# A change to a kernel

A Trainium2 kernel in raw Bass. Each change is traced through the code before it is run; then its result is given, and at the end why.

## The inputs

From the reference program:

~~~python
kernel_name = 'mk_gnn_resnorm_d4_gnn_r8_b416d5'
~~~

The reference program's inputs, by name, type and shape:

~~~text
x: float32 [6250, 48]
src: int32 [206250]
dst: int32 [206250]
edge_attr_40: float32 [206250, 40]
edge_weight: float32 [206250]
edge_weight1: float32 [206250, 1]
node_type_119: int32 [6250]
node_vec: float32 [6250]
L1_gnn_w_rel1: float32 [48, 48]
L1_gnn_w_root1: float32 [48, 48]
L1_gnn_b1: float32 [48]
L1_gnn_w_rel2: float32 [48, 48]
L1_gnn_w_root2: float32 [48, 48]
L1_gnn_b2: float32 [48]
L2_gnn_W1: float32 [48, 40]
L2_gnn_b1: float32 [48]
L2_gnn_W2: float32 [48, 48]
L2_gnn_b2: float32 [48]
L2_gnn_emb: float32 [119, 32]
L2_gnn_adaptW: float32 [32, 32]
L2_gnn_gamma: float32 [48]
L2_gnn_beta: float32 [48]
L3_gnn_W: float32 [48, 48]
L3_gnn_b: float32 [48]
~~~

## The kernel

This version passes the check below. Parts that the changes do not touch are left out, as marked.

~~~python
from contextlib import ExitStack
import concourse.bass as bass
from concourse import mybir
F32 = mybir.dt.float32
I32 = mybir.dt.int32
U32 = mybir.dt.uint32
BF16 = mybir.dt.bfloat16
F16 = mybir.dt.float16
ALU = mybir.AluOpType
ACT = mybir.ActivationFunctionType
AX = mybir.AxisListType
P = 128
H = 48
N = 6250
NT = -(-N // P)
NP = NT * P
E = 206250
HT = 13
LOOPS = 62
T = 2 * HT * LOOPS
EP = T * P
Q = 124
W = EP // Q
HE = HT * P
NEL = 119
G = 32
R = 40
CUTOFF = 6.0
EPS = 1e-5
BIG = 1e30
NTAB = 5
TROWS = NP + P
UW = H + 1 + G
DW = 10
DH = 64
AR = DH + DW - 1
WN = DW * NT
AB = 4
AW = H + 2
PADN = NP - 1
PT = 7
PC = PT * P
LN3 = 1.0986122886681098
PI = 3.141592653589793
def build(nc, x_n, dst_r, dst_c, src_c, src_f,  e1_r, ew_c, attr_t, z_f, nv_n,
          emb_t, emb, adapt_t, w_rel1, w_root1, b1, w_rel2, w_root2, b2,
          m_w1t, m_b1, m_w2t, m_b2, gamma, beta, w3, b3, out):
    xu_tab = nc.dram_tensor("xu_tab", [NP, UW], F32).ap()
    u_edges = nc.dram_tensor("u_edges", [2 * LOOPS, P, HT * G], F32).ap()
    adj = nc.dram_tensor("adj", [P, (NP + DH) * NT], BF16).ap()
    rel_f = nc.dram_tensor("rel_f", [Q, W], BF16).ap()
    sums = [nc.dram_tensor(f"sums{k}", [TROWS, H + 1], F32).ap() for k in range(NTAB)]
    with ExitStack() as ctx:
        def sb(name, shape, dt=F32):
            return ctx.enter_context(nc.sbuf_tensor(name, shape, dt))
        def sem(name):
            return ctx.enter_context(nc.semaphore(name))
        X = sb("X", [P, NT, H])
        HN = sb("HN", [P, NT, H])
        HMV = sb("HMV", [P, NT + 1, 3, UW], BF16)
        ACC = sb("ACC", [P, NT + 1, AW])
        rel_c = sb("rel_c", [P, T])
        ex_c = sb("ex_c", [P, T])
        cw_c = sb("cw_c", [P, T])
        src_i = sb("src_i", [P, T], I32)
        hoff = sb("hoff", [1, Q], I32)
        coff = sb("coff", [1, Q], I32)
        acol = sb("acol", [1, Q], I32)
        hcol = sb("hcol", [1, Q + 1], I32)
        deg = sb("deg", [P, NT])
        dinv = sb("dinv", [P, NT])
        nv = sb("nv", [P, NT])
        iota_f = sb("iota_f", [P, 2 * P])
        iota_p = sb("iota_p", [P, 2])
        dump_i = sb("dump_i", [P, 1])
        ident = sb("ident", [P, P])
        ident_b = sb("ident_b", [P, P], BF16)
        zero = sb("zero", [P, 512])
        iota_b = sb("iota_b", [P, 2 * P], BF16)
        rank_w = sb("rank_w", [P, 2])
# ... lines 81 to 106 left out
        cscan = sb("cscan", [1, 2, Q])
        cin = sb("cin", [Q, 2])
        base_r = sb("base_r", [Q, 1], I32)
        base_c = sb("base_c", [P, Q], I32)
        rel_r = sb("rel_r", [Q, W], BF16)
        diff = sb("diff", [P, HT])[:, :]
        diff2 = sb("diff2", [P, HT])[:, :]
        ACC_flat = ACC[:, :, :].rearrange("p a b -> p (a b)")
        HMV_flat = HMV[:, :, :, :].rearrange("p a c b -> p (a c b)")
        WORK = 28300
        work = sb("work", [P, WORK])
        def carve(at, rows, *shape):
            n = 1
            for s in shape:
                n *= s
            assert at[0] + n <= WORK, (at[0] + n, WORK)
            v = work[0:rows, at[0]:at[0] + n]
            at[0] += n
            if len(shape) == 2:
                v = v.rearrange("p (a b) -> p a b", b=shape[1])
            if len(shape) == 3:
                v = v.rearrange("p (a b c) -> p a b c", b=shape[1], c=shape[2])
            return v
        ps = ctx.enter_context(nc.psum_tensor("ps", [P, 8 * 512], F32))
# ... lines 131 to 140 left out
        dc_i = carve(a, P, T)
        tmp_c = ACC_flat[:, 0:T]
        ohz = carve(a, NEL, NP)
        z_b = ohz
        xu = carve([NT * G], P, NT, UW)
# ... lines 146 to 154 left out
        gw_p = [carve(a, P, HT, 74).bitcast(BF16) for _ in range(2)]
        fold_s = [carve(a, P, 2, AW) for _ in range(2)]
        win_s = carve(a, P, 2, HT)
        low_s = carve(a, P, 2, HT)
        iota_h = carve(a, P, WN // 2).bitcast(F16)
        win_oh = [carve(a, P, HT, WN // 2).bitcast(BF16) for _ in range(2)]
        low_oh = [carve(a, P, HT, P // 2).bitcast(BF16) for _ in range(2)]
        piece = [carve(a, P, AR * NT // 2 + 1).bitcast(BF16) for _ in range(2)]
        a = [max(a[0], prep_end)]
        win_c = carve(a, P, T)
        low_c = carve(a, P, T)
        toff = carve(a, 1, T).bitcast(I32)
        a = [0]
        attr_s = [carve(a, 2 * R, PC) for _ in range(2)]
        src_b = [carve(a, P, HT, P) for _ in range(2)]
        rel_b = [carve(a, P, HE // 2).bitcast(BF16) for _ in range(2)]
        oh_t = [carve(a, P, 2, HE // 2).bitcast(BF16) for _ in range(2)]
        hwin = [carve(a, P, 3 * UW).bitcast(BF16) for _ in range(2)]
        eq = [carve(a, P, HT, P // 2).bitcast(BF16) for _ in range(2)]
        s1t = [carve(a, 2 * H + 1, PC) for _ in range(2)]
# ... lines 175 to 181 left out
        smm = [carve(a, P, HT, H + 2) for _ in range(2)]
        first = carve(a, P, HT)
        srcf = carve(a, P, HT)
        sidx = [carve(a, P, HT) for _ in range(2)]
# ... lines 186 to 198 left out
        def pair(name):
            return [sem(f"{name}0"), sem(f"{name}1")]
# ... lines 201 to 231 left out
        iota_h_made = sem("iota_h_made")
        stage_step = sem("stage_step")
        win_ready = pair("win_ready")
        win_mm = sem("win_mm")
        win_taken = sem("win_taken")
        cleared = pair("cleared")
        carried = sem("carried")
        adj_stored = sem("adj_stored")
        store_turn = sem("store_turn")
        adj_zeroed = sem("adj_zeroed")
        piece_done = sem("piece_done")
        first_pass_over = sem("first_pass_over")
        block_in = [sem(f"block_in{r}") for r in range(AB)]
        block_used = sem("block_used")
        block_summed = sem("block_summed")
        fold_step = sem("fold_step")
        hwin_made = pair("hwin_made")
        xu_made = sem("xu_made")
        xu_stored = sem("xu_stored")
# ... lines 251 to 270 left out
        for k in range(1):
            passes.append({s: [sem(f"{s}{k}_{h}") for h in range(2)]
                           for s in ("idx_ready", "gathered", "used", "oh_ready")})
        u_free = [sem("u_free0"), sem("u_free1")]
        u_stored = [sem("u_stored0"), sem("u_stored1")]
        e_in = pair("e_in")
        z_mm = sem("z_mm")
# ... lines 278 to 281 left out
        hg_taken = sem("hg_taken")
        eq_made = pair("eq_made")
        gate_mm = pair("gate_mm")
        msg_made = pair("msg_made")
        summed = pair("summed")
        smm_taken = sem("smm_taken")
        sidx_made = pair("sidx_made")
        scattered = [sem(f"scattered{k}") for k in range(NTAB)]
        CH = PC // 2
        N_WTS = 15
        N_PREP = 9
        def wait(eng, s, v):
            if not (isinstance(v, int) and v <= 0):
                eng.wait_ge(s, v)
        def last_messages(eng, g, h):
            wait(eng, msg_made[1 - h], g + h)
        def bc(ap, n):
            return ap.unsqueeze(2).to_broadcast([ap.shape[0], ap.shape[1], n])
        def bm(ap, n):
            return ap.unsqueeze(1).to_broadcast([ap.shape[0], n, ap.shape[1]])
        def scatters_before(s, g):
            k = s % NTAB
            per = len(range(k, 2 * HT, NTAB))
            return g * per + s // NTAB
        def scatters_through(k, h, g):
            per = len(range(k, 2 * HT, NTAB))
            return g * per + len(range(k, (h + 1) * HT, NTAB))
        z_ps = [ps[0:2 * H, 512 * b:512 * b + CH] for b in (3, 7)]
        def ps_run(bank, off, n, w):
            c = 512 * bank + off
            return ps[:, c:c + n * w].rearrange("p (a b) -> p a b", b=w)
# ... lines 313 to 317 left out
        def slot(runs, k):
            for k0, n, v in runs:
                if k0 <= k < k0 + n:
                    return v[:, k - k0, :]
        part_sums = [ps[:, 1024 * h:1024 * (h + 1)].rearrange("p (w c) -> p w c", c=512) for h in range(2)]
        win_ps = [ps[:, 512 * (4 + j):512 * (4 + j) + WN] for j in range(4)]
        uv_ps = ps[:, 0:NT * 2 * G].rearrange("p (i c) -> p i c", c=2 * G)
        conv_ps = [ps[:, 512 * (3 + b):512 * (3 + b) + 10 * H].rearrange("p (a b) -> p a b", b=H) for b in range(5)]
        block = ctx.enter_context(nc.Block())
        @block.sync
        def _(sp):
            for dst, src in ((dr_i.bitcast(I32), dst_r), (e1_s, e1_r), (dc_i.bitcast(I32), dst_c),
                             (base_i.bitcast(I32), dst_c[0:1, :].to_broadcast([P, T])),
                             (src_i[:, :], src_c), (cw_c[:, :], ew_c), (X[:, :, :], x_n), (nv[:, :], nv_n),
                             (z_b.bitcast(I32), z_f.unsqueeze(0).to_broadcast([NEL, NP]))):
                sp.dma_start(dst, src).then_inc(prep_loaded, 16)
            sp.wait_ge(edges_init, 1)
            with nc.allow_non_contiguous_dma(reason="one element per row, once"):
                sp.dma_start(prev_i[1:Q, :], dst_r[0:Q - 1, W - 1:W]).then_inc(edge_ends, 16)
                sp.dma_start(next_i[0:Q - 1, :], dst_r[1:Q, 0:1]).then_inc(edge_ends, 16)
            for dst, src in ((wcat[0:H, 0, :], w_rel1), (wcat[H:2 * H, 0, :], w_root1), (wcat[2 * H:2 * H + 1, 0, :], b1.unsqueeze(0)),
                             (wcat[0:H, 1, :], w_rel2), (wcat[H:2 * H, 1, :], w_root2), (wcat[2 * H:2 * H + 1, 1, :], b2.unsqueeze(0)),
                             (w1t[0:R, 0:H], m_w1t), (w1t[R:2 * R, H:2 * H], m_w1t),
# ... lines 341 to 347 left out
            sp.wait_ge(rel_rows_made, 1)
            sp.dma_start(rel_f, rel_r[:, :]).then_inc(rel_stored, 16)
            sp.wait_ge(zeros_made, 1)
            for k in range(NTAB):
                flat = sums[k].rearrange("(p a) f -> p (a f)", p=P)
                for c in range(5):
                    sp.dma_start(flat[:, c * 490:(c + 1) * 490], zero[:, 0:490]).then_inc(tabs_zeroed, 16)
            sp.wait_ge(xu_made, 1)
            sp.dma_start(xu_tab.rearrange("(i p) f -> p i f", p=P), xu).then_inc(xu_stored, 16)
            tail = range(N * NT, (NP + DH) * NT, 1024)
            for c in tail:
                n = min(1024, (NP + DH) * NT - c)
                sp.dma_start(adj[:, c:c + n], zero[:, :].bitcast(BF16)[:, 0:n]).then_inc(adj_zeroed, 16)
            sp.wait_ge(adj_zeroed, 16 * len(tail))
            sp.sem_inc(u_free[0], 1)
            sp.sem_inc(u_free[1], 1)
            with sp.Fori(0, LOOPS) as g:
                for h in range(2):
                    sp.wait_ge(passes[0]["gathered"][h], (g + 1) * (16 * HT))
                    sp.dma_start(u_edges[bass.ds(g * 2 + h, 1)].rearrange("a p f -> (a p) f").rearrange("p (k f) -> p k f", f=G),
                                 G_ring[:, h, :, H + 1:UW]).then_inc(u_stored[h], 16)
                    c = sp.value_load(hoff[0:1, bass.ds(g * 2 + h, 1)], min_val=0, max_val=(N - 1) * NT)
                    sp.wait_ge(piece_done, g * 2 + (h + 1))
                    sp.sem_inc(store_turn, 1)
                    sp.dma_start(adj[:, bass.ds(c, DH * NT)], piece[h][:, 0:DH * NT]).then_inc(adj_stored, 16)
                    sp.wait_ge(u_stored[h], (g + 1) * 16)
                    sp.sem_inc(u_free[h], 1)
                    sp.wait_ge(adj_stored, (g * 2 + (h + 1)) * 16)
                    sp.sem_inc(store_turn, 1)
            sp.wait_ge(u_stored[0], 16 * LOOPS)
            sp.wait_ge(u_stored[1], 16 * LOOPS)
            def load_blocks(k):
                def load(i, r):
                    use = k * NT + i
                    wait(sp, block_used, use - AB + 1)
                    sp.sem_inc(store_turn, 1)
                    sp.dma_start(blocks[r], adj[:, bass.ds(i * (P * NT), P * NT)].rearrange("p (d a) -> p d a", a=NT)
                                 ).then_inc(block_in[r], 16)
                for i in range(AB):
                    load(i, (k * NT + i) % AB)
                with sp.Fori(1, NT // AB) as s:
                    for r in range(AB):
                        load(s * AB + r, (k * NT + r) % AB)
                for i in range(NT // AB * AB, NT):
                    load(i, (k * NT + i) % AB)
# ... lines 393 to 397 left out
            def edge_loads(g, h):
                n0 = g * (2 * HE) + h * HE
                wait(sp, z_used[h], g)
                wait(sp, eq_made[h], g)
                wait(sp, oht_made[h], g)
                wait(sp, msg_made[h], g)
                sp.dma_start(attr_s[h][0:R, :], attr_t[:, bass.ds(n0, PC)]).then_inc(e_in[h], 16)
                sp.dma_start(attr_s[h][R:2 * R, :], attr_t[:, bass.ds(n0 + (HE - PC), PC)]).then_inc(e_in[h], 16)
                sp.dma_start(src_b[h].rearrange("p a b -> p (a b)").bitcast(I32),
                             src_f[bass.ds(n0, HE)].unsqueeze(0).to_broadcast([P, HE])).then_inc(e_in[h], 16)
                sp.dma_start(rel_b[h], rel_f.rearrange("q w -> (q w)")[bass.ds(n0, HE)].unsqueeze(0).to_broadcast([P, HE])).then_inc(e_in[h], 16)
                sp.dma_start(u_s[h].rearrange("p a b -> p (a b)"),
                             u_edges[bass.ds(g * 2 + h, 1)].rearrange("a p f -> (a p) f")).then_inc(e_in[h], 16)
            edge_loads(0, 0)
            edge_loads(0, 1)
# ... lines 413 to 415 left out
            for k in range(NTAB):
                sp.wait_ge(scattered[k], 16 * scatters_before(k, LOOPS))
            sp.wait_ge(msg_made[1], LOOPS)
            for k in range(NTAB):
                if k >= 2:
                    sp.wait_ge(sums_added, k - 1)
                sp.dma_start(ld[k % 2], sums[k][0:NP, :].rearrange("(i p) f -> p i f", p=P)).then_inc(sums_in[k % 2], 16)
            sp.wait_ge(sums_used, 1)
            load_blocks(2)
# ... lines 425 to 430 left out
        def _(pool):
            nc.gpsimd.iota(iota_i[:, :], [[1, 2 * P]], base=0, channel_multiplier=0).then_inc(consts_made, 1)
            nc.gpsimd.iota(ip_i[:, :], [[P, 2]], base=0, channel_multiplier=1).then_inc(consts_made, 1)
            def gather_pass(k, table, width, stored, value):
                pz = passes[k]
                pool.wait_ge(stored, value)
                with pool.Fori(0, LOOPS) as g:
                    for h in range(2):
                        pool.wait_ge(pz["idx_ready"][h], g + 1)
                        pool.wait_ge(pz["used"][h], g + 1)
                        if k == 0:
                            pool.wait_ge(u_free[h], g + 1)
                        pool.sem_inc(pool_turn, 1)
                        for j in range(HT):
                            pool.indirect_dma_start((G_ring if k == 0 else G_parts)[:, h, j, 0:width], None, table,
                                                    bass.IndirectOffsetOnAxis(ap=idx_st.bitcast(U32)[:, h, j:j + 1], axis=0)
                                                    ).then_inc(pz["gathered"][h], 16)
            gather_pass(0, xu_tab, UW, xu_stored, 16)
            pool.wait_ge(tabs_zeroed, 80 * NTAB)
            def scatter(g):
                for h in range(2):
                    pool.wait_ge(sidx_made[h], g + 1)
                    pool.wait_ge(smm_taken, g * 2 + h + 1)
                    for j in range(HT):
                        s = h * HT + j
                        wait(pool, scattered[s % NTAB], scatters_before(s, g) * 16)
                        pool.sem_inc(pool_turn, 1)
                        pool.indirect_dma_start(sums[s % NTAB], bass.IndirectOffsetOnAxis(ap=sidx[h].bitcast(U32)[:, j:j + 1], axis=0),
                                                smm[h][:, j, 0:H + 1], None, compute_op=ALU.add).then_inc(scattered[s % NTAB], 16)
            scatter(0)
            with pool.Fori(1, LOOPS) as g:
                scatter(g)
        @block.scalar
        def _(act):
            def sqrt_step(n):
                act.wait_ge(sqrt_in, n)
                nc.scalar.activation(st[:, 2, :], st[:, 1, :], ACT.Sqrt).then_inc(sqrt_out, 1)
            def stage(k):
                pz = passes[k]
                def indices(g, h):
                    act.wait_ge(pz["used"][h], g + 1)
                    nc.scalar.copy(idx_st.bitcast(I32)[:, h, :], src_i[:, bass.ds(g * (2 * HT) + h * HT, HT)]).then_inc(pz["idx_ready"][h], 1)
                def columns(g, h):
                    wait(act, win_ready[h], g)
                    nc.scalar.copy(win_s[:, h, :], win_c[:, bass.ds(g * (2 * HT) + h * HT, HT)])
                    nc.scalar.copy(low_s[:, h, :], low_c[:, bass.ds(g * (2 * HT) + h * HT, HT)]).then_inc(stage_step, 1)
                def windows(g, h, first=False):
                    act.wait_ge(cleared[h], g + 1)
                    if not first:
                        c = act.value_load(coff[0:1, bass.ds(g * 2 + h, 1)], min_val=0, max_val=(DH - 1) * NT)
                        nc.scalar.copy(piece[h][:, 0:NT], piece[1 - h][:, bass.ds(c, NT)]).then_inc(carried, 1)
                    else:
                        act.nop().then_inc(carried, 1)
                    for j in range(HT):
                        c = act.value_load(toff[0:1, bass.ds(g * (2 * HT) + (h * HT + j), 1)], min_val=0, max_val=(DH - 1) * NT)
                        act.wait_ge(win_mm, g * (2 * HT) + (h * HT + j + 1))
                        ins = nc.scalar.copy(piece[h][:, bass.ds(c, WN)], win_ps[(h * HT + j) % 4])
                        ins.then_inc(win_taken, 1)
                    act.wait_ge(win_taken, g * (2 * HT) + (h + 1) * HT)
                    act.nop().then_inc(piece_done, 1)
                def both(g, first=False):
                    for h in range(2):
                        indices(g, h)
                        columns(g, h)
                        windows(g, h, first and h == 0)
                both(0, first=True)
                with act.Fori(1, LOOPS) as g:
                    both(g)
            def conv(m, K):
                for b in range(13):
                    n = min(4, NT - 4 * b)
                    act.wait_ge(cat_turned, 13 * m + b + 1)
                    nc.scalar.copy(cat_t[0:K, 4 * b:4 * b + n, :].rearrange("p a b -> p (a b)"),
                                   ps[0:K, 512 * (b % 3):512 * (b % 3) + n * P]).then_inc(cat_taken, 1)
            act.wait_ge(rank_arg, 1)
# ... lines 506 to 519 left out
            act.wait_ge(hmv_made, 1)
            def window(g, h):
                c = act.value_load(hcol[0:1, bass.ds(g * 2 + h, 1)], min_val=0, max_val=(NT - 1) * 3 * UW)
                nc.scalar.copy(hwin[h], HMV_flat[:, bass.ds(c, 6 * UW)]).then_inc(hwin_made[h], 1)
            window(0, 0)
            def take_sums(g, h):
                act.wait_ge(summed[h], g + 1)
                for k in range(NTAB):
                    wait(act, scattered[k], scatters_through(k, h, g - 1) * 16 if not (isinstance(g, int) and g == 0) else 0)
                for i, (k0, n, v) in enumerate(sum_runs):
                    ins = nc.scalar.copy(smm[h][:, k0:k0 + n, :], v)
                ins.then_inc(smm_taken, 1)
            def third(g, first=False):
                for h in range(2):
                    act.wait_ge(picked[h], g + 1)
# ... lines 535 to 538 left out
                    if h == 0:
                        wait(act, picked[1], g)
                    window(g + h, 1 - h)
                    wait(act, gate_mm[h], g)
                    for c in range(2):
                        act.wait_ge(z_mm, g * 4 + (2 * h + c + 1))
# ... lines 545 to 560 left out
        def _(pe):
            pe.wait_ge(wts_loaded, 16 * 21)
            nc.tensor.matmul(ps[0:NEL, 7 * 512:7 * 512 + G], embt[:, :], adt[:, :], start=True, stop=True).then_inc(ev_mm, 1)
            pe.wait_ge(ev_made, 1)
            pe.wait_ge(ohz_made, 1)
# ... lines 566 to 573 left out
            for c in range(2):
                ins = nc.tensor.transpose(ps[0:Q, 7 * 512 + 4 * Q + 4 * c:7 * 512 + 4 * Q + 4 * c + 1], cscan[0:1, c, :], ident[0:1, 0:1])
            ins.then_inc(carry_back, 1)
            pe.wait_ge(exp_made, 1)
            pe.wait_ge(uv_taken, 1)
            for b in range(HT):
                ins = nc.tensor.transpose(ps[:, b * P:b * P + Q], rst_b[:, b * P:(b + 1) * P], ident[0:Q, 0:Q])
            ins.then_inc(ex_turned, 1)
            def first_pass():
                pz = passes[0]
                for h in range(2):
                    pe.sem_inc(pz["used"][h], 1)
                width = 3 * (H + 1) + 1
                def window(g, h, j):
                    n = g * (2 * HT) + (h * HT + j)
                    c = pe.value_load(toff[0:1, bass.ds(n, 1)], min_val=0, max_val=(DH - 1) * NT)
                    if j == 0:
                        pe.wait_ge(win_ready[h], g + 1)
                        pe.wait_ge(carried, g * 2 + (h + 1))
                    o = win_ps[(h * HT + j) % 4]
                    nc.tensor.matmul(o, low_oh[h][:, j, :], win_oh[h][:, j, :], start=True, stop=False)
                    wait(pe, win_taken, n)
                    nc.tensor.matmul(o, ident_b[:, :], piece[h][:, bass.ds(c, WN)], start=False, stop=True).then_inc(win_mm, 1)
                def sums(g, h, first=False):
                    pe.wait_ge(pz["oh_ready"][h], g + 1)
                    pe.wait_ge(pz["gathered"][h], (g + 1) * (16 * HT))
                    for j in range(HT):
                        for w in range(2):
                            ins = nc.tensor.matmul(part_sums[h][:, w, 0:width], oh[:, h * HT + j, w * P:(w + 1) * P],
                                                   gw_p[h][:, j, 0:width], start=(j == 0), stop=(j == HT - 1))
                    ins.then_inc(pz["used"][h], 1)
                    for j in range(HT):
                        window(g, h, j)
                sums(0, 0)
                sums(0, 1)
                with pe.Fori(1, LOOPS) as g:
                    sums(g, 0)
                    sums(g, 1)
            def product(k):
                pe.wait_ge(rows_made, k + 1)
                def block(i, r, turn):
                    n = k * NT + i
                    pe.wait_ge(block_in[r], turn)
                    wait(pe, block_summed, n - AB + 1)
                    for a in range(NT):
                        ins = nc.tensor.matmul(ps[:, 512 * r:512 * r + 3 * H], blocks[r][:, :, a], parts[:, a, :],
                                               start=(a == 0), stop=(a == NT - 1))
                    ins.then_inc(block_used, 1)
                def turn(n):
                    return (n // AB + 1) * 16
# ... lines 624 to 650 left out
            def first_product(g, h):
                pe.wait_ge(e_in[h], (g + 1) * 80)
                last_messages(pe, g, h)
                for c in range(2):
                    ins = nc.tensor.matmul(z_ps[c], w1t[:, :], attr_s[h][:, c * CH:(c + 1) * CH], start=True, stop=True)
                    ins.then_inc(z_mm, 1)
                pe.wait_ge(z_mm, g * 4 + (2 * h + 2))
                pe.nop().then_inc(z_used[h], 1)
            def pick(g, h):
                pe.wait_ge(oht_made[h], g + 1)
                pe.wait_ge(hwin_made[h], g + 1)
                wait(pe, hg_taken, g * 2 + h)
                for j in range(HT):
                    for w in range(2):
                        for part in range(3):
                            ins = nc.tensor.matmul(slot(pick_runs, j), oh_t[h][:, w, j * P:(j + 1) * P],
                                                   hwin[h][:, (3 * w + part) * UW:(3 * w + part + 1) * UW],
                                                   start=(w == 0 and part == 0), stop=(w == 1 and part == 2))
                ins.then_inc(picked[h], 1)
            def combine(g, h):
                pe.wait_ge(msg_made[h], g + 1)
                pe.wait_ge(eq_made[h], g + 1)
                wait(pe, smm_taken, g * 2 + h)
                for j in range(HT):
                    o = slot(sum_runs, j)
                    for part in range(3):
                        nc.tensor.matmul(o[:, 0:H + 1], eq[h][:, j, :], msg_p[h][:, j, part * (H + 1):(part + 1) * (H + 1)],
                                         start=(part == 0), stop=(part == 2))
                    ins = nc.tensor.matmul(o[:, H + 1:H + 2], eq[h][:, j, :], rank_b[:, :], start=True, stop=True)
                ins.then_inc(summed[h], 1)
            def gates(g, h):
                pe.wait_ge(silu_done, g * 4 + (2 * h + 2))
                for q in range(PT):
                    ins = nc.tensor.matmul(gate_pairs[q], s1t[h][:, q * P:(q + 1) * P], w2b[:, :], start=True, stop=True)
                ins.then_inc(gate_mm[h], 1)
            def third(g, first=False):
                for h in range(2):
                    pick(g, h)
                    if h == 1:
                        combine(g, 0)
                    elif not first:
                        combine(g - 1, 1)
                    first_product(g, h)
                    gates(g, h)
# ... lines 695 to 702 left out
        def _(dve):
            V = nc.vector
            n_step = [0]
            def step(ins):
                n_step[0] += 1
                ins.then_inc(dve_step, 1)
                dve.wait_ge(dve_step, n_step[0])
            def tt(o, x, y, op):
                step(V.tensor_tensor(o, x, y, op))
            def ts(o, x, s1, op0, s2=None, op1=None):
                step(V.tensor_scalar(o, x, s1, s2, op0, op1) if op1 is not None else V.tensor_scalar(o, x, s1, None, op0))
            def split(p, v, rest):
                step(V.tensor_copy(p[0], v))
                tt(rest, v, p[0], ALU.subtract)
                step(V.tensor_copy(p[1], rest))
                tt(p[2], rest, p[1], ALU.subtract)
            V.memset(zero[:, :], 0.0).then_inc(zeros_made, 1)
            step(V.memset(HMV[:, NT, :, :], 0.0))
            step(V.memset(w1t[:, :], 0.0))
# ... lines 722 to 728 left out
            step(V.tensor_copy(iota_p[:, :], ip_i[:, :]))
            ts(dump_i[:, :], iota_p[:, 0:1], float(NP), ALU.add)
            ts(ident[:, :], iota_f[:, 0:P], iota_p[:, 0:1], ALU.is_equal)
            step(V.tensor_copy(ident_b[:, :], ident[:, :]))
            step(V.tensor_copy(iota_b[:, :], iota_i[:, :]))
            ts(rank_w[:, 0:1], iota_p[:, 0:1], -LN3, ALU.mult, 63 * LN3, ALU.add)
            V.tensor_scalar(rank_w[:, 1:2], iota_p[:, 0:1], LN3, -63 * LN3, ALU.mult, ALU.add).then_inc(rank_arg, 1)
            dve.wait_ge(rank_made, 1)
# ... lines 737 to 740 left out
            dve.wait_ge(ev_mm, 1)
            V.tensor_copy(ev[:, G:2 * G], ps[0:NEL, 7 * 512:7 * 512 + G]).then_inc(ev_made, 1)
            bi = base_i.bitcast(I32)
            biq = bi.rearrange("p (q k) -> p q k", k=HT)
            ts(hoff[:, :], biq[0:1, :, 0], NT, ALU.mult)
            tt(toff[:, :].rearrange("p (q k) -> p q k", k=HT), biq[0:1, :, :], biq[0:1, :, 0].unsqueeze(2).to_broadcast([1, Q, HT]), ALU.subtract)
            ts(toff[:, :], toff[:, :], NT, ALU.mult)
            step(V.memset(coff[:, :], 0))
            tt(coff[:, 1:Q], hoff[:, 1:Q], hoff[:, 0:Q - 1], ALU.subtract)
            tt(win_c, dc_i.bitcast(I32), bi, ALU.subtract)
            ts(low_c.bitcast(I32), src_i[:, :], 7, ALU.logical_shift_right)
            step(V.scalar_tensor_tensor(out=win_c, in0=win_c, scalar=float(NT), in1=low_c.bitcast(I32), op0=ALU.mult, op1=ALU.add))
            ts(low_c.bitcast(I32), src_i[:, :], P - 1, ALU.bitwise_and)
            step(V.tensor_copy(low_c, low_c.bitcast(I32)))
            ts(base_c[:, :], bi.rearrange("p (q k) -> p q k", k=HT)[:, :, 0], -P, ALU.bitwise_and)
            tt(rel_c[:, :].rearrange("p (q k) -> p q k", k=HT), dc_i.bitcast(I32).rearrange("p (q k) -> p q k", k=HT),
               bc(base_c[:, :], HT), ALU.subtract)
            ts(acol[:, :], base_c[0:1, :], AW / P, ALU.mult)
            step(V.memset(hcol[:, :], 0))
            ts(hcol[:, 0:Q], base_c[0:1, :], 3 * UW / P, ALU.mult)
            dri = dr_i.bitcast(I32)
            ts(base_r[:, :], dri[:, 0:1], -P, ALU.bitwise_and)
            V.tensor_tensor(rel_r[:, :], dri, base_r[:, :].to_broadcast([Q, W]), ALU.subtract).then_inc(rel_rows_made, 1)
            step(V.tensor_copy(dr_f, dri))
            dve.wait_ge(edge_ends, 32)
# ... lines 766 to 768 left out
            tt(rst_b[:, 0:W - 1], dr_f[:, 0:W - 1], dr_f[:, 1:W], ALU.not_equal)
            ts(rst_b[:, 0:W - 1], rst_b[:, 0:W - 1], -BIG, ALU.mult)
            step(V.memset(rst_f, -BIG))
            step(V.tensor_copy(rst_f[:, 1:W], rst_b[:, 0:W - 1]))
# ... lines 773 to 794 left out
            for c, d in ((0, d0), (1, d1)):
                ts(mx_b, dr_f, d, ALU.not_equal, -BIG, ALU.mult)
                step(V.scalar_tensor_tensor(out=mx_f, in0=mx_b, scalar=cin[:, c:c + 1], in1=mx_f, op0=ALU.add, op1=ALU.max))
            V.tensor_tensor(mx_b, e1_s, mx_f, ALU.subtract).then_inc(shifted, 1)
            ts(dc_i.bitcast(I32), cw_c[:, :], 0.5 / CUTOFF, ALU.mult)
            step(V.scalar_tensor_tensor(out=tmp_c, in0=dc_i.bitcast(I32), scalar=-2 * CUTOFF, in1=cw_c[:, :], op0=ALU.mult, op1=ALU.add))
# ... lines 801 to 819 left out
            def scatter_operands(k):
# ... lines 821 to 824 left out
                def fold(g, h):
                    n = (g * 2 + h + n_fold) * 3
                    dve.wait_ge(pz["used"][h], g + 2)
                    c = dve.value_load(acol[0:1, bass.ds(g * 2 + h, 1)], min_val=0, max_val=(NT - 1) * AW)
                    v = part_sums[h][:, :, 0:3 * (H + ns)].rearrange("p w (c f) -> p w f c", c=3)
                    if k == 0:
                        V.tensor_copy(fold_s[h][:, :, H + 1], part_sums[h][:, :, 3 * (H + 1)]).then_inc(fold_step, 1)
                    else:
                        V.engine_nop().then_inc(fold_step, 1)
                    V.tensor_reduce(fold_s[h][:, :, 0:H + ns], v, AX.X, ALU.add).then_inc(fold_step, 1)
                    dve.wait_ge(fold_step, n + 2)
                    V.tensor_tensor(ACC_flat[:, bass.ds(c, 2 * AW)], ACC_flat[:, bass.ds(c, 2 * AW)],
                                    fold_s[h].rearrange("p a b -> p (a b)"), ALU.add).then_inc(fold_step, 1)
                def operands(g, h, first=False):
                    t0 = g * (2 * HT) + h * HT
                    if k == 0:
                        dve.wait_ge(stage_step, g * 2 + (h + 1))
                        wait(dve, win_mm, g * (2 * HT) + (h - 1) * HT)
                        for j in range(HT):
                            V.tensor_scalar(win_oh[h][:, j, :], iota_h, win_s[:, h, j:j + 1], None, ALU.is_equal)
                            ins = V.tensor_scalar(low_oh[h][:, j, :], iota_b[:, 0:P], low_s[:, h, j:j + 1], None, ALU.is_equal)
                        ins.then_inc(win_ready[h], 1)
                        wait(dve, adj_stored, (g * 2 + (h - 1)) * 16)
                        V.memset(piece[h], 0.0).then_inc(cleared[h], 1)
                    dve.wait_ge(pz["used"][h], g + 1)
                    ins = V.tensor_tensor(oh[:, h * HT:(h + 1) * HT, :], bm(iota_b[:, :], HT), bc(rel_c[:, bass.ds(t0, HT)], 2 * P), ALU.is_equal)
                    if k > 0:
                        ins.then_inc(pz["oh_ready"][h], 1)
                    if h == 1:
                        fold(g, 0)
                    elif not first:
                        fold(g - 1, 1)
                    if k == 0:
                        n = g * 2 + h
                        dve.wait_ge(pz["gathered"][h], (g + 1) * (16 * HT))
                        p = [gw_p[h][:, :, c * (H + 1):(c + 1) * (H + 1)] for c in range(3)]
                        V.tensor_tensor(gw[h], G_ring[:, h, :, 0:H + 1], bc(ex_c[:, bass.ds(t0, HT)], H + 1), ALU.mult).then_inc(gw_step, 1)
                        dve.wait_ge(gw_step, n * 4 + 1)
                        V.tensor_copy(p[0], gw[h]).then_inc(gw_step, 1)
                        dve.wait_ge(gw_step, n * 4 + 2)
                        V.tensor_tensor(gw_r, gw[h], p[0], ALU.subtract).then_inc(gw_step, 1)
                        dve.wait_ge(gw_step, n * 4 + 3)
                        V.tensor_copy(p[1], gw_r).then_inc(gw_step, 1)
                        dve.wait_ge(gw_step, n * 4 + 4)
                        V.tensor_tensor(p[2], gw_r, p[1], ALU.subtract).then_inc(pz["oh_ready"][h], 1)
                step(V.memset(ACC[:, :, :], 0.0))
                for c in range(0, WN, P):
                    n = min(P, WN - c)
                    ts(iota_h[:, c:c + n], iota_f[:, 0:n], float(c), ALU.add)
                for h in range(2):
                    step(V.memset(fold_s[h], 0.0))
                    if k == 0:
                        step(V.memset(gw_p[h][:, :, 3 * (H + 1)], 1.0))
                operands(0, 0, first=True)
                operands(0, 1)
                with dve.Fori(1, LOOPS) as g:
                    operands(g, 0)
                    operands(g, 1)
                fold(LOOPS - 1, 1)
                dve.wait_ge(fold_step, folds[0] * 3)
                dve.wait_ge(adj_stored, 16 * 2 * LOOPS)
            def table_rows(v):
                split([parts[:, :, c * H:(c + 1) * H] for c in range(3)], v, tb)
            def take_products(k):
                def take(i, r):
                    n = k * NT + i
                    dve.wait_ge(block_used, n + 1)
                    v = ps[:, 512 * r:512 * r + 3 * H].rearrange("p (c f) -> p f c", c=3)
                    V.tensor_reduce(ACC_flat[:, bass.ds(i * AW, H)], v, AX.X, ALU.add).then_inc(block_summed, 1)
                with dve.Fori(0, NT // AB) as s:
                    for r in range(AB):
                        take(s * AB + r, (k * NT + r) % AB)
                for i in range(NT // AB * AB, NT):
                    take(i, (k * NT + i) % AB)
                dve.wait_ge(block_summed, (k + 1) * NT)
            n_norm = [0]
            def layernorm(v, o, sq, gain=None, shift=None):
                n_norm[0] += 1
                step(V.tensor_reduce(st[:, 0, :], v, AX.X, ALU.add))
                ts(st[:, 0, :], st[:, 0, :], -1.0 / H, ALU.mult)
                tt(v, v, bc(st[:, 0, :], H), ALU.add)
                tt(sq, v, v, ALU.mult)
# ... lines 907 to 926 left out
            layernorm(ta, X[:, :, :], tb)
            dve.wait_ge(u_stored[0], 16 * LOOPS)
            dve.wait_ge(u_stored[1], 16 * LOOPS)
            table_rows(X[:, :, :])
            V.engine_nop().then_inc(rows_made, 1)
            def make_cat(first):
                step(V.tensor_copy(cat[:, :, 0:H], ACC[:, 0:NT, 0:H]))
                step(V.tensor_copy(cat[:, :, H:2 * H], (X if first else HN)[:, :, :]))
                V.memset(cat[:, :, 2 * H:2 * H + 1], 1.0).then_inc(cat_made, 1)
# ... lines 936 to 956 left out
            def own(s, v):
                dve.wait_ge(s, v)
            def turned_one_hots(g, h):
                dve.wait_ge(e_in[h], (g + 1) * 80)
                wait(dve, picked[h], g)
                V.tensor_scalar(oh_t[h][:, 0, :], rel_b[h], iota_p[:, 0:1], None, ALU.is_equal)
                V.tensor_scalar(oh_t[h][:, 1, :], rel_b[h], iota_p[:, 1:2], None, ALU.is_equal).then_inc(oht_made[h], 1)
            def equals(g, h):
                t0 = g * (2 * HT) + h * HT
                dve.wait_ge(e_in[h], (g + 1) * 80)
                wait(dve, summed[h], g)
                V.tensor_tensor(eq[h], src_b[h].bitcast(I32), bc(src_i[:, bass.ds(t0, HT)], P), ALU.is_equal).then_inc(eq_made[h], 1)
            def targets(g, h):
                n = g * 2 + h
                t0 = g * (2 * HT) + h * HT
                dve.wait_ge(smm_taken, n + 1)
                V.tensor_scalar(first, smm[h][:, :, H + 1], rank_c[:, 0:1], 2.0, ALU.mult, ALU.is_gt).then_inc(idx_step, 1)
                V.tensor_copy(srcf, src_i[:, bass.ds(t0, HT)]).then_inc(idx_step, 1)
                own(idx_step, n * 4 + 2)
                V.tensor_scalar(diff, srcf, -1.0, dump_i[:, 0:1], ALU.mult, ALU.add).then_inc(idx_step, 1)
                own(idx_step, n * 4 + 3)
                V.tensor_tensor(diff2, first, diff, ALU.mult).then_inc(idx_step, 1)
                own(idx_step, n * 4 + 4)
                if not (isinstance(g, int) and g == 0):
# ... lines 981 to 983 left out
            def messages(g, h):
# ... lines 985 to 998 left out
                own(msg_step, n * 11 + 7)
                V.tensor_tensor(m[:, :, 0:H], m[:, :, 0:H], bc(cw_c[:, bass.ds(t0, HT)], H), ALU.mult).then_inc(msg_step, 1)
                own(msg_step, n * 11 + 8)
                wait(dve, summed[h], g)
                p = [msg_p[h][:, :, c * (H + 1):(c + 1) * (H + 1)] for c in range(3)]
                V.tensor_copy(p[0], m).then_inc(msg_step, 1)
                own(msg_step, n * 11 + 9)
                V.tensor_tensor(msg_r, m, p[0], ALU.subtract).then_inc(msg_step, 1)
                own(msg_step, n * 11 + 10)
                V.tensor_copy(p[1], msg_r).then_inc(msg_step, 1)
                own(msg_step, n * 11 + 11)
                V.tensor_tensor(p[2], msg_r, p[1], ALU.subtract).then_inc(msg_made[h], 1)
            def third(g, first=False, last=False):
                for h in range(2):
                    if h == 1:
# ... lines 1014 to 1065 left out
_INS = ["x_n", "dst_r", "dst_c", "src_c", "src_f", "e1_r", "ew_c", "attr_t", "z_f", "nv_n",
        "emb_t", "emb", "adapt_t", "w_rel1", "w_root1", "b1", "w_rel2", "w_root2", "b2",
        "m_w1t", "m_b1", "m_w2t", "m_b2", "gamma", "beta", "w3", "b3"]
def kernel(**inputs):
# ... lines 1070 to 1073 left out
    def arr(name):
        return _np.asarray(inputs[name])
    def pad(a, n, fill=0):
        return _np.concatenate([a, _np.full((n - a.shape[0],) + a.shape[1:], fill, a.dtype)])
# ... lines 1078 to 1095 left out
    for name in _INS:
        a = _np.ascontiguousarray(lay[name])
        arrays[f"in_{name}_dram"] = a
        args.append(nc.dram_tensor(f"in_{name}_dram", a.shape, _mybir.dt.from_np(a.dtype), kind="ExternalInput").ap())
    args.append(nc.dram_tensor("out_0_dram", (N, H), _mybir.dt.float32, kind="ExternalOutput").ap())
# ... lines 1101 to 1104 left out
~~~

## The check

Each version is built for the chip and then run in the instruction-level simulator with its race detector on. The run must end, and the outputs must be finite and agree with the reference within bounds. A version can fail by a data race, a semaphore race, a deadlock, NaN or inf, wrong values, a read of memory that it has not written, or a refusal by the build. The simulator fills memory that was never written with NaN and refuses most reads of bytes that still belong to an earlier tile.

## Change 1, to the kernel above

~~~diff
--- before.py
+++ after.py
@@ -62,7 +62,7 @@
         rel_c = sb("rel_c", [P, T])
         ex_c = sb("ex_c", [P, T])
         cw_c = sb("cw_c", [P, T])
-        src_i = sb("src_i", [P, T], I32)
+        src_i = sb("src_i", [P, T + HT], I32)
         hoff = sb("hoff", [1, Q], I32)
         coff = sb("coff", [1, Q], I32)
         acol = sb("acol", [1, Q], I32)
@@ -113,7 +113,7 @@
         diff2 = sb("diff2", [P, HT])[:, :]
         ACC_flat = ACC[:, :, :].rearrange("p a b -> p (a b)")
         HMV_flat = HMV[:, :, :, :].rearrange("p a c b -> p (a c b)")
-        WORK = 28300
+        WORK = 28290
         work = sb("work", [P, WORK])
         def carve(at, rows, *shape):
             n = 1
@@ -161,8 +161,8 @@
         low_oh = [carve(a, P, HT, P // 2).bitcast(BF16) for _ in range(2)]
         piece = [carve(a, P, AR * NT // 2 + 1).bitcast(BF16) for _ in range(2)]
         a = [max(a[0], prep_end)]
-        win_c = carve(a, P, T)
-        low_c = carve(a, P, T)
+        win_c = carve(a, P, T + HT)
+        low_c = carve(a, P, T + HT)
         toff = carve(a, 1, T).bitcast(I32)
         a = [0]
         attr_s = [carve(a, 2 * R, PC) for _ in range(2)]
@@ -238,7 +238,6 @@
         carried = sem("carried")
         adj_stored = sem("adj_stored")
         store_turn = sem("store_turn")
-        adj_zeroed = sem("adj_zeroed")
         piece_done = sem("piece_done")
         first_pass_over = sem("first_pass_over")
         block_in = [sem(f"block_in{r}") for r in range(AB)]
@@ -288,8 +287,7 @@
         sidx_made = pair("sidx_made")
         scattered = [sem(f"scattered{k}") for k in range(NTAB)]
         CH = PC // 2
-        N_WTS = 15
-        N_PREP = 9
+        TAIL = -(-(NP + DH - N) * NT // 1024)
         def wait(eng, s, v):
             if not (isinstance(v, int) and v <= 0):
                 eng.wait_ge(s, v)
@@ -328,7 +326,7 @@
         def _(sp):
             for dst, src in ((dr_i.bitcast(I32), dst_r), (e1_s, e1_r), (dc_i.bitcast(I32), dst_c),
                              (base_i.bitcast(I32), dst_c[0:1, :].to_broadcast([P, T])),
-                             (src_i[:, :], src_c), (cw_c[:, :], ew_c), (X[:, :, :], x_n), (nv[:, :], nv_n),
+                             (src_i[:, 0:T], src_c), (cw_c[:, :], ew_c), (X[:, :, :], x_n), (nv[:, :], nv_n),
                              (z_b.bitcast(I32), z_f.unsqueeze(0).to_broadcast([NEL, NP]))):
                 sp.dma_start(dst, src).then_inc(prep_loaded, 16)
             sp.wait_ge(edges_init, 1)
@@ -354,11 +352,10 @@
                     sp.dma_start(flat[:, c * 490:(c + 1) * 490], zero[:, 0:490]).then_inc(tabs_zeroed, 16)
             sp.wait_ge(xu_made, 1)
             sp.dma_start(xu_tab.rearrange("(i p) f -> p i f", p=P), xu).then_inc(xu_stored, 16)
-            tail = range(N * NT, (NP + DH) * NT, 1024)
-            for c in tail:
+            for k in range(TAIL):
+                c = N * NT + k * 1024
                 n = min(1024, (NP + DH) * NT - c)
-                sp.dma_start(adj[:, c:c + n], zero[:, :].bitcast(BF16)[:, 0:n]).then_inc(adj_zeroed, 16)
-            sp.wait_ge(adj_zeroed, 16 * len(tail))
+                sp.dma_start(adj[:, c:c + n], zero[:, :].bitcast(BF16)[:, 0:n]).then_inc(adj_stored, 16)
             sp.sem_inc(u_free[0], 1)
             sp.sem_inc(u_free[1], 1)
             with sp.Fori(0, LOOPS) as g:
@@ -366,14 +363,14 @@
                     sp.wait_ge(passes[0]["gathered"][h], (g + 1) * (16 * HT))
                     sp.dma_start(u_edges[bass.ds(g * 2 + h, 1)].rearrange("a p f -> (a p) f").rearrange("p (k f) -> p k f", f=G),
                                  G_ring[:, h, :, H + 1:UW]).then_inc(u_stored[h], 16)
+                    sp.wait_ge(u_stored[h], (g + 1) * 16)
+                    sp.sem_inc(u_free[h], 1)
                     c = sp.value_load(hoff[0:1, bass.ds(g * 2 + h, 1)], min_val=0, max_val=(N - 1) * NT)
                     sp.wait_ge(piece_done, g * 2 + (h + 1))
                     sp.sem_inc(store_turn, 1)
+                    sp.wait_ge(adj_stored, g * 32 + (16 * (TAIL + h)))
+                    sp.sem_inc(store_turn, 1)
                     sp.dma_start(adj[:, bass.ds(c, DH * NT)], piece[h][:, 0:DH * NT]).then_inc(adj_stored, 16)
-                    sp.wait_ge(u_stored[h], (g + 1) * 16)
-                    sp.sem_inc(u_free[h], 1)
-                    sp.wait_ge(adj_stored, (g * 2 + (h + 1)) * 16)
-                    sp.sem_inc(store_turn, 1)
             sp.wait_ge(u_stored[0], 16 * LOOPS)
             sp.wait_ge(u_stored[1], 16 * LOOPS)
             def load_blocks(k):
@@ -482,6 +479,9 @@
                     else:
                         act.nop().then_inc(carried, 1)
                     for j in range(HT):
+                        if j == 3:
+                            columns(g + h, 1 - h)
+                            indices(g + h, 1 - h)
                         c = act.value_load(toff[0:1, bass.ds(g * (2 * HT) + (h * HT + j), 1)], min_val=0, max_val=(DH - 1) * NT)
                         act.wait_ge(win_mm, g * (2 * HT) + (h * HT + j + 1))
                         ins = nc.scalar.copy(piece[h][:, bass.ds(c, WN)], win_ps[(h * HT + j) % 4])
@@ -490,9 +490,9 @@
                     act.nop().then_inc(piece_done, 1)
                 def both(g, first=False):
                     for h in range(2):
-                        indices(g, h)
-                        columns(g, h)
                         windows(g, h, first and h == 0)
+                indices(0, 0)
+                columns(0, 0)
                 both(0, first=True)
                 with act.Fori(1, LOOPS) as g:
                     both(g)
@@ -593,8 +593,10 @@
                     o = win_ps[(h * HT + j) % 4]
                     nc.tensor.matmul(o, low_oh[h][:, j, :], win_oh[h][:, j, :], start=True, stop=False)
                     wait(pe, win_taken, n)
-                    nc.tensor.matmul(o, ident_b[:, :], piece[h][:, bass.ds(c, WN)], start=False, stop=True).then_inc(win_mm, 1)
-                def sums(g, h, first=False):
+                    nc.tensor.matmul(o[:, 0:NT], ident_b[:, :], piece[h][:, bass.ds(c, NT)], start=False, stop=True).then_inc(win_mm, 1)
+                def sums(g, h):
+                    for j in range(HT):
+                        window(g, h, j)
                     pe.wait_ge(pz["oh_ready"][h], g + 1)
                     pe.wait_ge(pz["gathered"][h], (g + 1) * (16 * HT))
                     for j in range(HT):
@@ -602,8 +604,6 @@
                             ins = nc.tensor.matmul(part_sums[h][:, w, 0:width], oh[:, h * HT + j, w * P:(w + 1) * P],
                                                    gw_p[h][:, j, 0:width], start=(j == 0), stop=(j == HT - 1))
                     ins.then_inc(pz["used"][h], 1)
-                    for j in range(HT):
-                        window(g, h, j)
                 sums(0, 0)
                 sums(0, 1)
                 with pe.Fori(1, LOOPS) as g:
@@ -747,10 +747,12 @@
             ts(toff[:, :], toff[:, :], NT, ALU.mult)
             step(V.memset(coff[:, :], 0))
             tt(coff[:, 1:Q], hoff[:, 1:Q], hoff[:, 0:Q - 1], ALU.subtract)
-            tt(win_c, dc_i.bitcast(I32), bi, ALU.subtract)
-            ts(low_c.bitcast(I32), src_i[:, :], 7, ALU.logical_shift_right)
-            step(V.scalar_tensor_tensor(out=win_c, in0=win_c, scalar=float(NT), in1=low_c.bitcast(I32), op0=ALU.mult, op1=ALU.add))
-            ts(low_c.bitcast(I32), src_i[:, :], P - 1, ALU.bitwise_and)
+            tt(win_c[:, 0:T], dc_i.bitcast(I32), bi, ALU.subtract)
+            step(V.memset(src_i[:, T:T + HT], 0))
+            step(V.memset(win_c[:, T:T + HT], 0.0))
+            ts(low_c[:, 0:T].bitcast(I32), src_i[:, 0:T], 7, ALU.logical_shift_right)
+            step(V.scalar_tensor_tensor(out=win_c[:, 0:T], in0=win_c[:, 0:T], scalar=float(NT), in1=low_c[:, 0:T].bitcast(I32), op0=ALU.mult, op1=ALU.add))
+            ts(low_c.bitcast(I32), src_i[:, 0:T + HT], P - 1, ALU.bitwise_and)
             step(V.tensor_copy(low_c, low_c.bitcast(I32)))
             ts(base_c[:, :], bi.rearrange("p (q k) -> p q k", k=HT)[:, :, 0], -P, ALU.bitwise_and)
             tt(rel_c[:, :].rearrange("p (q k) -> p q k", k=HT), dc_i.bitcast(I32).rearrange("p (q k) -> p q k", k=HT),
@@ -844,7 +846,8 @@
                             V.tensor_scalar(win_oh[h][:, j, :], iota_h, win_s[:, h, j:j + 1], None, ALU.is_equal)
                             ins = V.tensor_scalar(low_oh[h][:, j, :], iota_b[:, 0:P], low_s[:, h, j:j + 1], None, ALU.is_equal)
                         ins.then_inc(win_ready[h], 1)
-                        wait(dve, adj_stored, (g * 2 + (h - 1)) * 16)
+                        if not isinstance(g, int):
+                            dve.wait_ge(adj_stored, g * 32 + 16 * (TAIL + h - 1))
                         V.memset(piece[h], 0.0).then_inc(cleared[h], 1)
                     dve.wait_ge(pz["used"][h], g + 1)
                     ins = V.tensor_tensor(oh[:, h * HT:(h + 1) * HT, :], bm(iota_b[:, :], HT), bc(rel_c[:, bass.ds(t0, HT)], 2 * P), ALU.is_equal)
@@ -882,7 +885,7 @@
                     operands(g, 1)
                 fold(LOOPS - 1, 1)
                 dve.wait_ge(fold_step, folds[0] * 3)
-                dve.wait_ge(adj_stored, 16 * 2 * LOOPS)
+                dve.wait_ge(adj_stored, 16 * (TAIL + 2 * LOOPS))
             def table_rows(v):
                 split([parts[:, :, c * H:(c + 1) * H] for c in range(3)], v, tb)
             def take_products(k):
~~~

### Trace

1. The hunks in order.
- `src_i` grows to `[P, T + HT]`, and `WORK` drops from 28300 to 28290.
- `win_c` and `low_c` grow to T+HT; `toff` moves up.
- `adj_zeroed`, `N_WTS` and `N_PREP` go; `TAIL` comes.
- The `src_c` load targets `src_i[:, 0:T]`.
- The tail zeroing of `adj` now counts on `adj_stored`.
- In the SP loop the `u_stored` wait moves before the piece store. The `adj_stored` wait moves from after the store to before it.
- ACT issues `columns` and `indices` for the next half at j == 3 of `windows`.
- PE adds only NT columns of `piece`, and runs its windows before the part sums.
- DVE fills the padding of `src_i`, `win_c` and `low_c`, and has new `adj_stored` thresholds.

2. Constants. T = 2·13·62 = 1612, so T+HT = 1625. NT = 49 and NP = 6272. The tail is (6272+64−6250)·49 = 4214 columns, so TAIL = 5. The old `range` also gives five starts, the last with 118 columns. The same bytes are zeroed.

3. Space. `src_i` adds 52 bytes per partition and `work` gives back 40, a net 12 before any rounding. The carves lose 10 words and gain 26 ahead of `toff`. Several carves and `sb` calls are left out, so neither total can be formed, and no printed line shows an overflow.

4. Deleted names. `adj_zeroed` appears only in the replaced SP lines. Neither `N_WTS` nor `N_PREP` is used in a printed line. PE waits for `16 * 21` by literal, which disagrees with N_WTS = 15, so that constant was stale. N_PREP = 9 matches the nine prep loads, but any use of it would be in left-out lines.

5. Does the last prefetch leave its buffers? At g = 61, h = 1 the calls are `columns(62, 0)` and `indices(62, 0)`. They start at 62·26 = 1612 and end at 1625, exactly the new width.
Who writes those bytes? `step(V.memset(src_i[:, T:T + HT], 0))` and the `win_c` memset do. `low_c` comes from `src_i[:, 0:T + HT]` through the AND, after the memset's `step`, and is converted whole. The load writes disjoint columns. All are VectorE accesses to SBUF, with 4-byte operands.

6. Is `win_s[h']` overwritten too early? Number the halves n = 2g + h. In windows(n), ACT fetches half n+1, which shares its slot with n−1. `columns(g + h, 1 - h)` waits for `win_ready[1-h]` ≥ g+h. For n = 0 that is `columns(0,1)` with no wait and a fresh slot. For n = 1 it is `win_ready[0]` ≥ 1, so operands(0,0) has read it. For n = 123, `win_ready[0]` ≥ 62 is met by operands(61,0).

7. Is `idx_st` overwritten under a gather? `indices` for n+1 waits for `used` of half n−1. PE raises that after `gathered` of n−1, so the descriptors have been consumed. At the extra call, `used[0]` ≥ 63 is the initial 1 plus 62 calls of `sums`, reachable because sums(61,0) precedes window(61,1). The surplus `idx_ready` and `stage_step` increments have no printed waiter needing an exact count. These writes precede the final `piece_done`, hence the final store and DVE's last `adj_stored` wait.

8. Can DVE clear `piece` while ACT still reads it for the carry? DVE's half n+1 now starts on a `stage_step` raised inside windows(n). The carry copy is issued before j = 0, and `columns` follows at j == 3. The Trainium skill states that ScalarE's queue is strict FIFO, which alone need not be completion. However, before j == 3 ACT has waited for `win_mm` of j = 0..2, and PE's j = 0 waits for `carried`, the increment on that copy. The carry has therefore completed.

9. `adj_stored` values. Before store n SP waits for `g * 32 + (16 * (TAIL + h))` = 16·(5+n). At n = 0 that is 80, all five tail DMAs; at n = 1 it is 96; at n = 123 it is 2048. Each is every earlier increment, so stores to overlapping DRAM are serial.
The DMA page of the Trainium skill warns that two DMAs sharing a semaphore can fill each other's count. The tail DMAs are concurrent, but only their full sum is awaited, and no later store starts before it.

10. The DVE threshold `g * 32 + 16 * (TAIL + h - 1)` is 16·(5+n−1), the completion of stores 0..n−2, and store n−2 is what read `piece[h]`. At g = 1, h = 0 it is 96, after store 0. At g = 0 the skip is right, since neither slot has been stored. The final 16·(5+124) = 2064 covers everything.

11. SP no longer waits for store 123 itself. Does a block load read `adj` too soon? The lines before the first `load_blocks` are left out. DVE's printed wait for 2064 ends the first pass, and `rows_made` follows it. How SP is released is not printed, so no fault can be read from it.

12. PE reordering. `window` calls `value_load(toff...)` before waiting for `win_ready`, and the earlier `oh_ready` wait has gone from in front of it. Is `toff` written by then? DVE makes `toff` under `step` before the `cscan` work, and PE has already transposed `cscan` and waited for `exp_made`. DVE raises `shifted` after `toff` as well.
The first window matmuls write banks 4–7. `uv_ps` reaches bank 6, and `uv_taken` precedes. Bank 7 held `ev` and the carries; `win_ready` follows DVE's reads, and `carried` follows ACT's earlier work. The `ex_turned` transposes lie in banks 0–3, whose part sums still wait for `oh_ready`.

13. Bank reuse at a seam: after h = 1, j = 12 (bank 5) comes j = 0 on bank 4, last used two windows back. The preceding `wait(pe, win_taken, n)` covers that window, so no two engines meet on the bank.

14. Deadlock? windows(n) at j = 3 needs `win_ready` and `used` of n−1. On PE, sums(n−1) precedes window(n). Its `oh_ready` needs gather n−1, fetched during windows(n−2), and fold(n−2), whose sums came earlier. DVE's memset for n needs store n−2. SP's store n−2 needs `piece_done` n−2, and `u_free` is now released before that wait. Every edge points backwards.

15. Does adding only 49 of 490 columns lose counts? The copy rewrites all WN columns. Columns past NT in `piece` must therefore be zero before window j, which holds if no earlier edge has a destination above this tile's first. The carry at each chunk seam copies only `piece[1 - h][:, bass.ds(c, NT)]` into a cleared piece, so the passing code depends on that order already. The `min_val=0` offsets and the run-boundary tests agree with sorted destinations. Padding falls in the last tile; if it holds PADN = 6271, it is at least 22 rows past a real base, outside ten rows.
PSUM: the first matmul's `start=True` writes all 490 columns, and the second adds to 49 whose bits are set. The skill says `last_mm` has no observable effect on hardware, so there a narrower `stop` leaves readable data.

16. Weighing. No printed line leads to a fault. The riskiest new access is the 49-column add; the NT-wide carry into a cleared piece closes it. The shared `adj_stored` count is closed by the wait for all earlier stores. What remains is unprinted: the space total, any use of `N_PREP`, and the wait before the block loads. The forecast is a pass.

Verdict before the run: it passes the check (chance of passing: 82 in 100).

### Result

The version passed the check.

## Why change 1 passed

A near version failed with a semaphore race:

~~~text
SemaphoreRace: DVE (I-6468) waits for semaphore $140 adj_stored >= 64, which can be met by SP (I-115) (incremented it to 16), SP (I-116) (incremented it to 32), SP (I-117) (incremented it to 48), SP (I-118) (incremented it to 64) and also by SP (I-116) (incremented it to 32), SP (I-117) (incremented it to 48), SP (I-118) (incremented it to 64), SP (I-119) (incremented it to 80): on hardware the wait may pass after either.
~~~

From that version to this one:

~~~diff
--- before.py
+++ after.py
@@ -63,5 +63,5 @@
         ex_c = sb("ex_c", [P, T])
         cw_c = sb("cw_c", [P, T])
-        src_i = sb("src_i", [P, T + 2 * HT], I32)
+        src_i = sb("src_i", [P, T + HT], I32)
         hoff = sb("hoff", [1, Q], I32)
         coff = sb("coff", [1, Q], I32)
@@ -480,7 +480,7 @@
                         act.nop().then_inc(carried, 1)
                     for j in range(HT):
-                        if j == HT // 2:
+                        if j == 3:
                             columns(g + h, 1 - h)
-                            indices(g + 1, h)
+                            indices(g + h, 1 - h)
                         c = act.value_load(toff[0:1, bass.ds(g * (2 * HT) + (h * HT + j), 1)], min_val=0, max_val=(DH - 1) * NT)
                         act.wait_ge(win_mm, g * (2 * HT) + (h * HT + j + 1))
@@ -493,5 +493,4 @@
                         windows(g, h, first and h == 0)
                 indices(0, 0)
-                indices(0, 1)
                 columns(0, 0)
                 both(0, first=True)
@@ -750,5 +749,5 @@
             tt(coff[:, 1:Q], hoff[:, 1:Q], hoff[:, 0:Q - 1], ALU.subtract)
             tt(win_c[:, 0:T], dc_i.bitcast(I32), bi, ALU.subtract)
-            step(V.memset(src_i[:, T:T + 2 * HT], 0))
+            step(V.memset(src_i[:, T:T + HT], 0))
             step(V.memset(win_c[:, T:T + HT], 0.0))
             ts(low_c[:, 0:T].bitcast(I32), src_i[:, 0:T], 7, ALU.logical_shift_right)
@@ -848,5 +847,6 @@
                             ins = V.tensor_scalar(low_oh[h][:, j, :], iota_b[:, 0:P], low_s[:, h, j:j + 1], None, ALU.is_equal)
                         ins.then_inc(win_ready[h], 1)
-                        dve.wait_ge(adj_stored, g * 32 + 16 * (TAIL + h - 1))
+                        if not isinstance(g, int):
+                            dve.wait_ge(adj_stored, g * 32 + 16 * (TAIL + h - 1))
                         V.memset(piece[h], 0.0).then_inc(cleared[h], 1)
                     dve.wait_ge(pz["used"][h], g + 1)
~~~

The easiest place to break is the merge of the tail zeroing onto `adj_stored`. SP issues TAIL = 5 DMAs of 16 each on it with no wait between them, so until 80 has arrived no lower value names particular DMAs.

DVE's threshold `g * 32 + 16 * (TAIL + h - 1)` is 64 at g = 0, h = 0. The near version waited there unconditionally, and the message shows it: `adj_stored >= 64` is met by I-115 to I-118 and equally by I-116 to I-119. At h = 1 the value is 80, the full sum.

This version's `if not isinstance(g, int):` skips both waits of trip 0, where no store has yet read `piece[h]`. The first DVE threshold is then 96. SP waits for 80 before store 0 and for 96 before store 1, so 96 can only mean all five tail DMAs plus store 0. Each later store likewise waits for everything earlier.

Before the change, zeroing counted on its own `adj_zeroed`, awaited in full, and `wait` dropped integer thresholds at or below zero.

The deciding rule comes from the message. The DMA page of the Trainium skill agrees: DMAs in flight that share a semaphore can fill each other's count. A chip run of either version: not run.

The trace in hindsight. The forecast was right. Steps 9 and 10 decided it: step 9 notes that the tail DMAs are concurrent "but only their full sum is awaited", and step 10 puts the first DVE threshold at 96. Step 10 justifies the skip by unused slots and leaves out that the skipped value would have been 64, a partial sum. Steps 3, 4 and 11 rested on left-out lines, step 12 partly, and step 15 inferred sorted destinations. For the simulator, the pass settles the space total, any unseen use of `N_PREP`, SP's release before the block loads, and the 49-column add on the test's inputs.

To carry over. When several unordered DMAs are moved onto a semaphore that other waits count on, evaluate every wait's threshold on the first trips, and check that none falls between the count before those DMAs and the count with all of them.
